# A change to a kernel

A Trainium2 kernel in raw Bass. Each change is traced through the code before it is run; then its result is given, and at the end why.

## The inputs

From the reference program:

~~~python
kernel_name = 'mk_flamingo_gated_d4_seqx_r8_6d53f1'
~~~

The reference program's inputs, by name, type and shape:

~~~text
x: float32 [16, 256, 128]
ctx_1024: float32 [16, 64, 128]
mask_Bx1xSxS2_ik1: int32 [16, 1, 256, 64]
g_xattn: float32 [4]
g_ffn: float32 [4]
L0_xattn_WQ: float32 [16, 128, 64]
L0_xattn_WK: float32 [16, 128, 64]
L0_xattn_WV: float32 [16, 128, 64]
L0_xattn_WO: float32 [1024, 128]
L0_ffn_weight: float32 [128, 128]
L0_ffn_bias: float32 [128]
L0_ffn_delta_w: float32 [128, 4]
L0_ffn_delta_act: float32 [1]
L1_xattn_Wv: float32 [8, 8]
L1_xattn_Wk: float32 [8, 8]
L1_xattn_Wq: float32 [8, 8]
L1_ffn_proj: float32 [128, 16]
L1_ffn_C1: float32 [16, 64]
L1_ffn_Win1: float32 [129, 64]
L1_ffn_Wout1: float32 [512, 64]
L1_ffn_C2: float32 [16, 64]
L1_ffn_Win2: float32 [513, 64]
L1_ffn_Wout2: float32 [128, 64]
L2_xattn_w_sim: float32 [384]
L2_xattn_b_sim: float32 [1]
L2_xattn_W_qv: float32 [512, 128]
L2_xattn_b_qv: float32 [128]
L2_ffn_input_ids: int32 [2, 64]
L2_ffn_gate_w: float32 [16, 128]
L2_ffn_gate_b: float32 [16]
L2_ffn_w13: float32 [16, 128, 128]
L2_ffn_w2: float32 [16, 128, 64]
L2_ffn_w13_s: float32 [128, 128]
L2_ffn_w2_s: float32 [128, 64]
L3_xattn_Wq: float32 [128, 128]
L3_xattn_bq: float32 [128]
L3_xattn_Wk: float32 [128, 128]
L3_xattn_bk: float32 [128]
L3_xattn_Wv: float32 [128, 128]
L3_xattn_bv: float32 [128]
L3_xattn_Wp: float32 [128, 128]
L3_xattn_bp: float32 [128]
L3_ffn_Wg: float32 [128, 8]
L3_ffn_W_in: float32 [8, 128, 512]
L3_ffn_W_out: float32 [8, 256, 128]
~~~

## The kernel

This version passes the check below. Parts that the changes do not touch are left out, as marked.

~~~python
import concourse.bass as bass
from concourse import mybir
from contextlib import ExitStack
class Steps:
    def __init__(self, eng, sem):
        self.eng, self.sem, self.n, self.base = eng, sem, 0, 0
    def __call__(self, ins):
        ins.then_inc(self.sem, 1)
        self.n += 1
        self.eng.wait_ge(self.sem, self.base + self.n)
    def loop(self, start, end, per, body):
        before = self.n
# ... lines 13 to 17 left out
def flamingo_stack(nc, A, out):
    f32, bf16, i32, u32 = mybir.dt.float32, mybir.dt.bfloat16, mybir.dt.int32, mybir.dt.uint32
    ALU, ACT, AX = mybir.AluOpType, mybir.ActivationFunctionType, mybir.AxisListType
    MUL, ADD, SUB, MAX, MIN = ALU.mult, ALU.add, ALU.subtract, ALU.max, ALU.min
    ds = bass.ds
    B, S, D, T = 16, 256, 128, 64
    NT = B * S // 128
    H, HD = 16, D // 16
    TPG = 4
    NG = NT // TPG
    BPG = TPG * 128 // S
    GW = TPG * 128
    HT = H * T
# ... lines 31 to 34 left out
    NE3, F3, TOP3 = 8, 256, 2
    CAP3 = -(-TOP3 * B * S * 5 // (4 * NE3))
    ROUND = 1.5 * 2 ** 22
    ctx = ExitStack()
    with ctx:
        def sb(name, shape, dt=f32):
            return ctx.enter_context(nc.sbuf_tensor(name, shape, dt))
# ... lines 42 to 48 left out
        mean, rstd = sb("mean", [128, NT]), sb("rstd", [128, NT])
        lnt = sb("lnt", [128, 4, NT])
        ctxT = sb("ctxT", [128, B * T])
        big_a, big_b = sb("big_a", [128, B * HT]), sb("big_b", [128, B * HT])
        att = sb("att", [128, 4 * HT])
# ... lines 54 to 57 left out
        xnT = sb("xnT", [128, 2, GW])
# ... lines 59 to 63 left out
        tg = sb("tg", [128, 8])
        ident = sb("ident", [128, 128])
# ... lines 66 to 68 left out
        tri, onesb = sb("tri", [128, 128], bf16), sb("onesb", [128, 128], bf16)
        negI = sb("negI", [128, HT // 2], bf16)
        sel = sb("sel", [128, 4 * T], bf16)
        msplit, msplitT = sb("msplit", [128, 2, 128], bf16), sb("msplitT", [128, S], bf16)
        head8 = sb("head8", [128, H // 2])
        causal = sb("causal", [2 * T, 128], bf16)
        ones = sb("ones", [1, 128])
# ... lines 76 to 82 stand in the diff
        deltas = sb("deltas", [128, 5])
        qsc = sb("qsc", [128, 2, 3, 16])
        wq0, wq0T = sb("wq0", [128, D]), sb("wq0T", [128, D])
        lg = sb("lg", [128, NT, E1])
        kconst = sb("kconst", [128, 3, E1])
        gateb = sb("gateb", [128, NE2])
        psum = ctx.enter_context(nc.psum_tensor("bank", [128, 8 * 512], f32))
        bank = [psum[:, 512 * i:512 * (i + 1)] for i in range(8)]
# ... lines 91 to 94 left out
        dve_step, pool_step = sem("dve_step"), sem("pool_step")
        ln_var, ln_root = sem("ln_var"), sem("ln_root")
        tables_done, pool_set = sem("tables_done"), sem("pool_set")
# ... lines 98 to 125 left out
        front_sems = Front()
# ... lines 127 to 129 left out
        keys_mm, keys_evac = sem("keys_mm"), sem("keys_evac")
# ... lines 131 to 148 left out
        T3, F3S = NG, {"xn": NG + 3, "xT": 2 * NG, "xT_evac": 2 * NG, "lg": 2 * NG}
        dma_second = [sem(f"dma_second{n}") for n in range(2)]
        SLOTTED, RETURNED = 16 * NT, 16 * NT + 16 * NE3 * CAP3 // 128
# ... lines 152 to 158 left out
        ROW_L0, ROW_QV, ROW_P = range(3)
# ... lines 160 to 168 left out
        def scratch(store, at, parts, *shape):
            n = 1
            for k in shape:
                n *= k
            v = store[0:parts, at:at + n]
            names = " ".join("abcd"[:len(shape)])
            return v.rearrange(f"p ({names}) -> p {names}", **dict(zip("abcd", shape))) if len(shape) > 1 else v
# ... lines 176 to 181 left out
        wg3 = late(128, NE3)
# ... lines 183 to 205 left out
        cT, comb2 = scratch(att, 3584, 64, 128), scratch(att, 3712, 128, NE2, TPG)
        dz2, left2, on2 = (scratch(att, 3776 + 64 * k, 128, TPG, NE2) for k in range(3))
        mx82, small2 = scratch(att, 3968, 128, TPG, 8), scratch(att, 4000, 128, 2, TPG)
        ST3 = CAP3 // 128
# ... lines 210 to 216 stand in the diff
        xs = scratch(big_a, 0, 128, NE3, ST3, W3)
        yt = scratch(big_a, 0, 128, TOP3, NT * D)
        xsT, ga, hf = scratch(big_b, 0, 128, 2, GW), scratch(big_b, 1024, 128, 3, GW), scratch(big_b, 10240, 128, 2, 2, GW)
        mx83, ix83 = scratch(big_b, 2560, 128, NT, 8), scratch(big_b, 2816, 128, NT, 8).bitcast(u32)
        onehot = big_b[:, 3072:3328].bitcast(bf16).rearrange("p (k e t) -> p k e t", k=TOP3, e=NE3)
        idx2, slots3 = scratch(big_b, 3328, 128, TOP3, NT), scratch(big_b, 3392, 128, TOP3, NT).bitcast(i32)
        rank = scratch(big_b, 3456, 128, TOP3 * NE3 * TPG + NE3)
        kept, place = scratch(big_b, 3528, 128, TOP3, NE3, TPG), scratch(big_b, 3592, 128, TOP3, NE3, TPG)
        room, origin = scratch(big_b, 3656, 128, TOP3, NE3), scratch(big_b, 3672, 128, TOP3, NE3)
        counts = big_b[:, 3688:3704].bitcast(bf16).rearrange("p (n c) -> p n c", n=2)
        packed = scratch(big_b, 3704, 128, TOP3, TPG)
        token, slot_no = scratch(big_b, 3712, 128, NT).bitcast(i32), scratch(big_b, 3744, 128, ST3).bitcast(i32)
# ... lines 229 to 234 stand in the diff
        mask_int = big_a[:, 0:B * S].bitcast(i32)
        notmask = big_a[:, B * S:B * S * 3 // 2].bitcast(bf16).rearrange("p (b s) -> p b s", b=B)
        pT = att[:, 0:2 * HT].rearrange("p (i c s) -> p i c s", i=4, c=2)
        qT = vals[:, 4:8, :].rearrange("p (n a) d -> p n (a d)", n=2)
        SETTLED, FIRST_NORMED, FIRST_SIMILAR = NT - TPG, 3 * TPG, 5 * TPG
# ... lines 240 to 257 left out
        def _(sp):
# ... lines 259 to 267 left out
            for half in range(2):
                sp.dma_start(causal[T * half:T * half + T, :], A["causal"]).then_inc(dma_const, 16)
                sp.dma_start(negI[64 * half:64 * half + 64, :], A["negI"][:, 0:HT // 2]).then_inc(dma_const, 16)
            for r in range(4):
                for part in range(2):
                    at = 32 * r + 8 * part
                    sp.dma_start(spread8[at:at + 8, :], A["spread3"][0:8, 0:HT // 2]).then_inc(dma_const, 16)
                    at = 32 * r + 4 * part
                    sp.dma_start(sel[at:at + 4, :], A["spread3"][0:4, 0:4 * T]).then_inc(dma_const, 16)
            sp.dma_start(x[:, TPG:NT, :], A["x"][:, TPG:NT, :]).then_inc(dma_x, 16)
# ... lines 278 to 284 stand in the diff
            sp.wait_ge(pool_set, 1)
            sp.dma_start(rows3.rearrange("(p a r) c -> p a (r c)", p=128, r=8),
                         blank.rearrange("p r c -> p (r c)").unsqueeze(1).broadcast_to([128, ST3 * NE3 // 8, 8 * W3])
                         ).then_inc(dma_fill, 16)
            sp.dma_start(outs3.rearrange("(p r) d -> p r d", p=128),
                         blank[:, 0, 0:D].unsqueeze(1).broadcast_to([128, TOP3 * NT, D])).then_inc(dma_fill, 16)
            sp.wait_ge(layer_done, 1)
            for k in range(2):
                sp.dma_start(ctxN[T * k:T * k + T], A["ctxN"].rearrange("t (g k) d -> t k g d", k=2)[:, k]).then_inc(dma_w[1], 16)
# ... lines 294 to 300 left out
            for g in range(NG):
                sp.wait_ge(e.cT_evac, g + 1)
                sp.dma_start(gates2[g].rearrange("e (t p) -> (e t) p", p=128), cT).then_inc(dma_gates, 16)
                if g > 1:
                    sp.wait_ge(e.act, (NC2 - 1) * (g - 1))
                sp.wait_ge(dma_gates, 16 * (g + 1))
                if g == 1:
                    sp.wait_ge(dma_gb[1], 32)
                for chunks, done in ((slice(0, FIRST2), dma_gb_first), (slice(FIRST2, SECOND2), dma_gb[1]),
                                     (slice(SECOND2, 8), dma_gb[0])) if g == 0 else ((slice(0, 8), dma_gb[g % 2]),):
                    for half in range(2):
                        one = gates2[g].rearrange("(c h) n -> h c n", h=2)[half, chunks]
                        sp.dma_start(gb[64 * half:64 * half + 64, g % 2, chunks],
# ... lines 314 to 320 stand in the diff
                             ).then_inc(dma_span[n], 16)
            sp.wait_ge(dma_slots, RETURNED)
            for n in range(5):
                groups = [g for g in range(NG) if RETURN_OF[g] == n]
                columns = slice(groups[0] * GW, (groups[-1] + 1) * GW)
                for k in range(TOP3):
                    rows_k = outs3[k * B * S:(k + 1) * B * S].rearrange("(p t) d -> p (t d)", p=128)
                    sp.dma_start(yt[:, k, columns], rows_k[:, columns]).then_inc(dma_span[n], 16)
            for g in range(NG):
                sp.wait_ge(k3.added, g + 1)
# ... lines 331 to 333 left out
        def _(pe):
# ... lines 335 to 357 left out
            def layer1_key(n):
# ... lines 359 to 362 left out
                src = ctxT[:, n * 512:(n + 1) * 512] if n < 2 else keys_mid[n % 2]
# ... lines 364 to 470 left out
            def narrow_attention(L, s, G, down2=None):
# ... lines 472 to 512 left out
                def turned(b):
# ... lines 514 to 518 left out
                    for c in range(2):
                        for i in range(4):
                            rows_i, at = slice(32 * i, 32 * i + 32), 256 * (i % 2) + 128 * c
# ... lines 522 to 537 left out
                def shift(b):
                    pe.wait_ge(s.nmT_evac, t0 + b + 1)
# ... lines 540 to 545 left out
                def values(b):
                    if wide:
# ... lines 548 to 553 stand in the diff
                    mm.then_inc(s.v, 1)
                def weighted(b):
                    pe.wait_ge(s.v_evac, t0 + b + 1)
                    if b:
                        pe.wait_ge(s.y, t0 + b)
                    pe.wait_ge(s.exp, 2 * t0 + 2 * b + 2)
# ... lines 560 to 564 left out
                def output_tokens(b):
                    pe.wait_ge(s.o_evac, t0 + b + 1)
                    for j in range(2):
                        for c in range(2):
                            dst = bank[7][:, j * S:(j + 1) * S].rearrange("p (i c e) -> p i c e", i=4, c=2)[:, :, c]
                            mm = nc.tensor.transpose(dst, oF[:, c, j * 128:(j + 1) * 128], ident[:, :])
                    mm.then_inc(s.oT, 1)
# ... lines 572 to 633 stand in the diff
                    natural(0, 1)
                    turned(0)
# ... lines 636 to 655 left out
                def layer3():
# ... lines 657 to 672 left out
                    for b in range(B):
# ... lines 674 to 690 left out
                        if b:
                            projected(b - 1)
# ... lines 693 to 706 stand in the diff
                    layer1()
            def similarity_row():
# ... lines 709 to 789 left out
                def logits(g):
                    pe.wait_ge(front_sems.xT_evac, g + 1)
                    if g > 1:
                        pe.wait_ge(front_sems.lg_evac, g - 1)
                    at = 6 + g % 2 if g < NG - 1 else 6
                    if g == NG - 1:
                        pe.wait_ge(front_sems.lg_evac, g)
                    for j in range(TPG):
                        t = TPG * g + j
                        mm = nc.tensor.matmul(bank[at][:, j * E1:(j + 1) * E1], xnT_all[:, t * 128:(t + 1) * 128], proj1,
                                              start=True, stop=True)
                    mm.then_inc(front_sems.lg, 1)
# ... lines 802 to 878 left out
            def similarity_steps():
# ... lines 880 to 945 left out
                def turns(features2, logits2, gate_transpose2, up2):
                    for g in range(NG):
# ... lines 948 to 965 left out
                        attended(g)
                        weight_transposes(g)
# ... lines 968 to 973 stand in the diff
                    up2(0)
                    outputs_own(NG - 1)
# ... lines 976 to 981 left out
            def layer3_keys(n):
                if n:
                    pe.wait_ge(r_o_read, NG)
# ... lines 985 to 998 stand in the diff
                def logits(g):
                    pe.wait_ge(front_sems.xT_evac, F2S["xT_evac"] + g + 1)
                    for j in range(TPG):
                        t = TPG * g + j
                        mm = nc.tensor.matmul(bank[7][:, j * NE2:(j + 1) * NE2], xnT_all[:, t * 128:(t + 1) * 128], gatewT,
                                              start=True, stop=True)
                    mm.then_inc(front_sems.lg, 1)
                def gate_transpose(g):
                    pe.wait_ge(e.routed, g + 1)
                    nc.tensor.transpose(bank[7][0:64, 0:128], comb2.rearrange("p e t -> p (e t)"), ident[:, :]).then_inc(e.cT, 1)
# ... lines 1009 to 1113 left out
        def _(act):
# ... lines 1115 to 1208 left out
            def narrow_attention(L, s, scale):
                wide, t0 = L == 3, 0 if L == 1 else B
# ... lines 1211 to 1218 left out
                def maxima_evac(b):
                    act.wait_ge(s.nmT, t0 + b + 1)
                    nmT = bank[4][:, 0:128] if wide else bank[6][:, S:S + 128]
                    nc.scalar.copy(msplitT[:, :], nmT.bitcast(bf16)).then_inc(s.nmT_evac, 1)
                def exponentials(b):
                    act.wait_ge(s.shifted, t0 + b + 1)
                    for half in range(2):
                        nc.scalar.activation(pT[:, 2 * half:2 * half + 2].rearrange("p i c s -> p (i c s)"),
                                             psum[:, 1024 * half:1024 * (half + 1)], ACT.Exp, scale=scale).then_inc(s.exp, 1)
                def output_evac(b):
                    act.wait_ge(s.o, t0 + b + 1)
# ... lines 1230 to 1245 stand in the diff
                    if b == 0:
                        nc.scalar.activation(warm[:, 1:2], ones[0:1, 0:1], ACT.Exp)
# ... lines 1248 to 1252 left out
                for b in range(B):
# ... lines 1254 to 1259 left out
                    if wide and b:
                        turned_evac(b - 1)
# ... lines 1262 to 1270 stand in the diff
                for n in range(2):
                    act.wait_ge(m.rb, n + 1)
# ... lines 1273 to 1278 left out
            def quantised_ffn():
                def norms(g):
# ... lines 1281 to 1283 left out
                    for j in range(TPG):
                        t = TPG * g + j
                        ins = nc.scalar.activation(unrounded[:, g % 2, j], x[:, t], ACT.Identity, bias=lnt[:, 2, t:t + 1],
                                                   scale=rstd[:, t:t + 1])
                    ins.then_inc(q_normed, 1)
                def masks(k):
# ... lines 1290 to 1293 left out
                    nc.scalar.activation(notmask.rearrange("p b s -> p (b s)")[:, part], big_a[:, part], ACT.Relu,
                                         scale=-1.0, bias=1.0).then_inc(masked, 1)
# ... lines 1296 to 1369 left out
            def layer3_keys(n):
                act.wait_ge(keys_mm, (5, 7)[n])
                nc.scalar.activation(khat[:, n * 512:(n + 1) * 512], bank[(5, 7)[n]][:, :], ACT.Identity,
# ... lines 1373 to 1379 stand in the diff
            def similarity_attention():
                nc.scalar.activation(warm[:, 3:4], ones[0:1, 0:1], ACT.Exp)
                for g in range(NG):
# ... lines 1383 to 1391 left out
                    nc.scalar.copy(p4T, bank[2][:, 0:S]).then_inc(m.pT_evac, 1)
                    if g + 1 < NG:
# ... lines 1394 to 1399 stand in the diff
                    nc.scalar.copy(xnT_all[:, g * GW:(g + 1) * GW], bank[7][:, :]).then_inc(front_sems.xT_evac, 1)
                def scores(g):
                    act.wait_ge(front_sems.lg, F2S["lg"] + g + 1)
                    nc.scalar.activation(lg[:, TPG * g:TPG * g + TPG, :], bank[7][:, 0:TPG * NE2].rearrange(
                        "p (j e) -> p j e", j=TPG), ACT.Sigmoid).then_inc(front_sems.lg_evac, 1)
# ... lines 1405 to 1427 left out
            def experts3():
# ... lines 1429 to 1436 left out
                def features(q):
# ... lines 1438 to 1486 left out
        def _(pool):
# ... lines 1488 to 1493 left out
            def attention_norms(n, s):
                t0 = (n - 1) * B
                if n == 2:
                    pool.wait_ge(stats_ready, 8)
                for b in range(1 if n == 1 else 0, B):
# ... lines 1499 to 1510 left out
                    if n == 2:
                        pool.wait_ge(s.xn, t0 + b + 1)
                        tiles = x[:, 2 * b:2 * b + 2, :]
                        nc.gpsimd.tensor_tensor(tiles, tiles, pbias3[:, :].unsqueeze(1).broadcast_to([128, 2, D]),
# ... lines 1515 to 1522 stand in the diff
                    blocks = [v.rearrange("p j (n k) -> p (j n) k", k=32) for v in (unrounded[:, g % 2], xn[:, 1])]
                    nc.gpsimd.tensor_tensor(blocks[1], blocks[0], qsc[:, g % 2, 1, :].unsqueeze(2).broadcast_to([128, 16, 32]),
# ... lines 1525 to 1602 left out
                        pool.wait_ge(front_sems.xT, F2S["xT"] + g - 1)
# ... lines 1604 to 1626 left out
            def blank_rows():
                step(nc.gpsimd.memset(blank, 0.0))
                nc.gpsimd.memset(blank[:, :, ID], float(NOWHERE)).then_inc(pool_set, 1)
# ... lines 1630 to 1634 left out
            def to_slots(i, first):
                if not first:
                    pool.wait_ge(k3.slots, i + 1)
# ... lines 1638 to 1646 stand in the diff
            def from_slots():
                for q, (ex, start, n) in enumerate(CHUNKS3):
                    pool.wait_ge(e.o_read, e3["o_read"] + q + 1)
                    pool.wait_ge(k3.numbered, LOAD_OF[q] + 1)
                    for i in range(start, start + n):
                        nc.gpsimd.indirect_dma_start(
                            outs3, bass.IndirectOffsetOnAxis(numbers3[:, ex, i:i + 1].bitcast(u32), 0), xs[:, ex, i, 0:D], None,
                            bounds_check=TOP3 * B * S - 1, oob_is_err=False).then_inc(dma_slots, 16)
# ... lines 1655 to 1661 left out
            pool.wait_ge(tables_done, 1)
# ... lines 1663 to 1668 left out
            similarity_norms()
            norms_and_keys()
# ... lines 1671 to 1677 stand in the diff
        def _(dve):
            step = Steps(dve, dve_step)
            tensor_scalar, tensor_tensor, stt = (nc.vector.tensor_scalar, nc.vector.tensor_tensor,
# ... lines 1681 to 1683 left out
            def fold_weights():
                for n in range(1, 8, 2):
                    dve.wait_ge(kernel0_mm, n + 1)
                    dve.wait_ge(kernel0_evac, n)
                    src = bank[n][:, :]
# ... lines 1689 to 1733 left out
            def residual(n, t, o, out_read, count, tiles=1, statistics=True):
                view = x[:, ds(t, tiles), :]
                gate = tg[:, n // 2 + 4 * (n % 2):n // 2 + 4 * (n % 2) + 1]
                stt(view, o.rearrange("p (j d) -> p j d", d=D), gate, view, MUL, ADD).then_inc(out_read, 1)
                dve.wait_ge(out_read, count)
                if statistics:
                    token_statistics(t, tiles)
            def token_statistics(t, tiles):
                for j in range(tiles):
                    nc.vector.bn_stats(stats[:, ds(t + j, 1), :].rearrange("p a k -> p (a k)"),
                                       x[:, ds(t + j, 1), :].rearrange("p a d -> p (a d)"))
# ... lines 1745 to 1837 left out
            def narrow_attention(L, s, last_output):
                wide, t0 = L == 3, 0 if L == 1 else B
                n = 2 if L == 1 else 6
                heads = "p (k a e) -> p k a e"
                def maxima(b, j):
                    dve.wait_ge(s.nat, 2 * t0 + 2 * b + j + 1)
                    nc.vector.tensor_reduce(nmax[:, j], psum[:, 2048:3072].rearrange("p (h t) -> p h t", t=T),
                                            AX.X, MAX, negate=True).then_inc(s.free, 1)
                def split(b):
                    dve.wait_ge(s.free, 2 * t0 + 2 * b + 2)
                    both = nmax.rearrange("p j (i h) -> p (j i) h", h=4)
                    parts = msplit.rearrange("p j (i e) -> p (j i) e", e=32)
                    step(nc.vector.tensor_copy(parts[:, :, 0:4], both))
                    tensor_tensor(parts[:, :, 4:8], both, parts[:, :, 0:4], SUB).then_inc(s.split, 1)
                def values(b):
# ... lines 1853 to 1858 stand in the diff
                        dst = vz[rows_a, b % 2, :, 9 * a:9 * a + HD]
                        if wide:
# ... lines 1861 to 1864 left out
                    ins.then_inc(s.v_evac, 1)
                def output(b):
                    dve.wait_ge(s.oT, t0 + b + 1)
# ... lines 1868 to 1870 left out
                    tensor_tensor(y.rearrange("p j (k a d) -> p (j k) a d", a=2, d=HD), o[:, :, :, 0:HD],
                                  sums.unsqueeze(3).broadcast_to([128, 16, 2, HD]), MUL).then_inc(s.y, 1)
                def added(b):
                    tiles = x[:, 2 * b:2 * b + 2, :]
                    dve.wait_ge(s.y, t0 + b + 1)
                    step(stt(tiles, y[:, :, :], tg[:, 1:2], tiles, MUL, ADD))
                    token_statistics(2 * b, 2)
# ... lines 1878 to 1884 stand in the diff
                def constants():
                    number = kconst[:, 2, 0:NE3]
# ... lines 1887 to 1897 stand in the diff
                    step(ins)
                    for t in (2 * c, 2 * c + 1):
# ... lines 1900 to 1931 stand in the diff
                    maxima(0, 0)
                    last_output(NG - 1)
# ... lines 1934 to 1967 left out
                def layer3():
# ... lines 1969 to 1973 left out
                    rest = slice(SETTLED, NT)
                    for b in range(B):
# ... lines 1976 to 1981 left out
                        if b == 1:
                            dve.wait_ge(layer_done, 7)
# ... lines 1984 to 1993 stand in the diff
                        if b == 0:
                            token_statistics(SETTLED, TPG)
                            nc.vector.drain().then_inc(layer_done, 1)
                        if b == 1:
                            first_root(rest)
                            better_root(rest)
# ... lines 2000 to 2032 stand in the diff
                else:
                    layer1()
# ... lines 2035 to 2072 left out
                def wide(self, v):
                    return v.unsqueeze(2).broadcast_to([128, NT // 4, E1])
# ... lines 2075 to 2280 left out
            def experts2(last_output):
# ... lines 2282 to 2337 left out
                for n in range(LAG + 1, NC2 * NG):
# ... lines 2339 to 2360 left out
                    if g == NG - 1 and c == LAG + 1:
                        first_root(slice(0, SETTLED))
                        better_root(slice(0, SETTLED))
# ... lines 2364 to 2369 stand in the diff
                step(tensor_scalar(v, variance, LN_EPS, None, ADD))
                step(tensor_scalar(r.bitcast(i32), v.bitcast(i32), -0.5, float(0x5f3759df), MUL, ADD))
                for _ in range(3):
# ... lines 2373 to 2375 left out
            def gates3():
                newton_root(deviation, var3, tmp3, xw[:, :, VAR])
                by_tile = lambda v: v.rearrange("p t k -> p k t")
                first = mx83[:, :, 0:1]
# ... lines 2380 to 2483 left out
        "spread3": np.tile(np.repeat(np.eye(16), 64, axis=1), (3, 1)).astype(bf),
# ... lines 2485 to 2529 left out
~~~

## The check

Each version is built for the chip and then run in the instruction-level simulator with its race detector on. The run must end, and the outputs must be finite and agree with the reference within bounds. A version can fail by a data race, a semaphore race, a deadlock, NaN or inf, wrong values, a read of memory that it has not written, or a refusal by the build. The simulator fills memory that was never written with NaN and refuses most reads of bytes that still belong to an earlier tile. The race detector takes semaphore waits and drains, with what follows from them, as order. Queue order serves between TensorE's matmuls and transposes, except in the row-tile case below; on another engine it does not order a compute instruction's write after an earlier compute instruction's read, whatever the distance. It also counts as data races, when nothing orders them, two engines on one PSUM bank and 32-partition quadrant, reads included; two matmuls from different row tiles of one tiling mode into one bank and quadrant; and two Pool instructions in which different Q7 cores both read or both write the same 16 partitions, the cores being counted from each operand's start partition. A wait on an engine's compute instruction covers its earlier compute instructions. Most reads of SBUF or PSUM bytes last written under another tensor's name are refused, padding included.

## Change 1, to the kernel above

~~~diff
--- before.py
+++ after.py
@@ -76,7 +76,8 @@
         warm = sb("warm", [1, 8])
         rows = sb("rows", [1, 4, D])
         wblk = sb("wblk", [128, 3, D])
-        wp3 = sb("wp3", [128, D])
+        wp3x = sb("wp3x", [128, D + 8])
+        wp3 = wp3x[:, 0:D]
         vbias3, pbias3 = sb("vbias3", [128, D]), sb("pbias3", [128, D])
         colb = sb("colb", [128, 8])
         khat = sb("khat", [128, B * T])
@@ -210,7 +211,9 @@
         CHUNKS3 = [(ex, i, n) for ex in range(NE3) for i, n in (
             ((0, TPG), (TPG, 3), (ST3 - 3, 3)) if ex < NE3 - 1 else ((0, 3), (3, 3), (ST3 - TPG, TPG)))]
         NOWHERE = 1 << 20
-        NB3 = NT // TPG
+        ROUTED3 = [(TPG * i, TPG) for i in range(NT // TPG)]
+        NB3 = len(ROUTED3)
+        SECONDS = [sum(16 * n for _, n in ROUTED3[i % 2:i + 1:2]) for i in range(NB3)]
         rows3 = nc.dram_tensor("expert_rows", (NE3 * CAP3, W3), f32).ap()
         outs3 = nc.dram_tensor("expert_outs", (TOP3 * B * S, D), f32).ap()
         blank = big_b[:, region3:region3 + 8 * W3].rearrange("p (r c) -> p r c", c=W3)
@@ -229,6 +232,9 @@
         slot_f, numbers3 = scratch(big_b, 3754, 128, ST3), scratch(big_b, 3764, 128, NE3, ST3).bitcast(i32)
         second, gate3 = scratch(big_b, 3844, 128, NE3, ST3), scratch(big_b, 3924, 128, TOP3, NT)
         deviation, var3, tmp3 = (lnt[:, k] for k in range(3))
+        spread3 = lnt[:, 1]
+        PX = D + NE3
+        wp3T, gate_row = scratch(att, 2600, 128, D + 1), rows[:, 3, 0:NE3]
         pr, small3 = scratch(att, 0, 128, NT, NE3 + TOP3), scratch(att, 384, 128, 8, TOP3, NT)
         limits = scratch(att, 896, 128, NE3, NT)
         slot_var, slot_root, slot_tmp, slot_shift = (scratch(att, 1920 + 80 * k, 128, NE3, ST3) for k in range(4))
@@ -278,7 +284,7 @@
             sp.dma_start(wblk[:, :, :], A["blk1"]).then_inc(dma_blk, 16)
             for k, (dst, src) in enumerate(((deltas, "deltas"), (kconst, "kconst"), (rows, "rows"), (colb, "colb"),
                                             (gateb, "gateb"), (vbias3, "vbias3"), (wq0, "wq0"), (wp3, "wp3"))):
-                sp.dma_start(dst[:], A[src]).then_inc(dma_late, 16)
+                sp.dma_start(dst[:] if src != "wp3" else dst, A[src]).then_inc(dma_late, 16)
             sp.wait_ge(keys_evac, 2 * H)
             for dst, src in early:
                 sp.dma_start(dst, src).then_inc(dma_w[0], 16)
@@ -314,7 +320,7 @@
                                      one.unsqueeze(0).broadcast_to([64] + list(one.shape))).then_inc(done, 16)
             sp.wait_ge(dma_slots, SLOTTED)
             for n in range(2):
-                sp.wait_ge(dma_second[n], SLOTTED // 2)
+                sp.wait_ge(dma_second[n], max(SECONDS[n::2]))
             for n, (start, end, low, high) in enumerate(LOADS):
                 sp.dma_start(xs[:, start:end, low:high],
                              rows3[start * CAP3:end * CAP3].rearrange("(e p i) c -> p e i c", p=128, i=ST3)[:, :, low:high]
@@ -548,6 +554,9 @@
                         pe.wait_ge(s.free, 2 * t0 + 2 * b + 2)
                     elif b:
                         pe.wait_ge(s.exp, 2 * b - 1)
+                    for j in range(2 if wide else 0):
+                        nc.tensor.matmul(bank[5][:, 472 + j * NE3:472 + (j + 1) * NE3], xnT[:, b % 2, j * 128:(j + 1) * 128],
+                                         wg3, start=True, stop=True)
                     for a in range(2):
                         mm = nc.tensor.matmul(bank[5 if wide else 0][64 * a:64 * a + 64, 0:128], ctxT[:, b * T:(b + 1) * T], wblk[:, 2],
                                               start=True, stop=True)
@@ -572,62 +581,41 @@
                 def output_features(b):
                     pe.wait_ge(s.y, t0 + b + 1)
                     pe.wait_ge(s.q_evac, min(b + 4, B))
-                    if b and b < B - 1:
-                        pe.wait_ge(s.p_read, b)
-                        for j in range(2):
-                            nc.tensor.transpose(bank[6][:, j * 128:(j + 1) * 128], x[:, 2 * (b - 1) + j], ident[:, :])
                     for j in range(2):
                         mm = nc.tensor.transpose(bank[6][:, S + j * 128:S + (j + 1) * 128], y[:, j], ident[:, :])
                     mm.then_inc(s.yT, 1)
                 def projection(b):
+                    both = bank[5][:, 128:128 + 2 * PX].rearrange("p (j c) -> p j c", j=2)
                     for j in range(2):
-                        dst = bank[5][:, 128 + j * 128:128 + (j + 1) * 128]
-                        mm = nc.tensor.matmul(dst, xnT[:, 1, S + j * 128:S + (j + 1) * 128], wp3[:, :],
-                                              start=True, stop=True)
-                    mm.then_inc(s.p, 1)
-                def logits(features, dst):
-                    for j in range(2):
-                        mm = nc.tensor.matmul(dst[:, j * NE3:(j + 1) * NE3], features[:, j * 128:(j + 1) * 128], wg3,
-                                              start=True, stop=True)
-                    mm.then_inc(front_sems.lg, 1)
+                        nc.tensor.matmul(both[:, j], xnT[:, 1, S + j * 128:S + (j + 1) * 128], wp3x[:, :],
+                                         start=True, stop=False, skip_group_check=True)
+                    nc.tensor.matmul(both[:, :, D:PX], ones[:, :], gate_row.unsqueeze(1).broadcast_to([1, 2, NE3]),
+                                     start=False, stop=True, skip_group_check=True).then_inc(s.p, 1)
                 def ranks(i, dst):
                     pe.wait_ge(k3.marked, i + 1)
-                    marks = onehot[:, :, :, TPG * i:TPG * i + TPG]
-                    view = dst[:, 0:64].rearrange("p (k e t) -> p k e t", k=TOP3, e=NE3)
+                    first, n = ROUTED3[i]
+                    marks = onehot[:, :, :, first:first + n]
+                    pairs = TOP3 * NE3
+                    view = dst[:, 0:pairs * n].rearrange("p (k e t) -> p k e t", k=TOP3, e=NE3)
                     nc.tensor.matmul(view, tri[:, :], marks, start=True, stop=False, skip_group_check=True)
-                    for t in range(TPG - 1):
-                        nc.tensor.matmul(view[:, :, :, t + 1:TPG], onesb[:, :],
-                                         marks[:, :, :, t:t + 1].broadcast_to([128, TOP3, NE3, TPG - 1 - t]),
-                                         start=False, stop=i == 0 and t == TPG - 2, skip_group_check=True)
+                    for t in range(n - 1):
+                        nc.tensor.matmul(view[:, :, :, t + 1:n], onesb[:, :],
+                                         marks[:, :, :, t:t + 1].broadcast_to([128, TOP3, NE3, n - 1 - t]),
+                                         start=False, stop=i == 0 and t == n - 2, skip_group_check=True)
                     if i:
-                        nc.tensor.matmul(dst[:, 0:64].rearrange("p (c t) -> p c t", t=TPG), onesb[:, :],
-                                         counts[:, (i - 1) % 2].unsqueeze(2).broadcast_to([128, TOP3 * NE3, TPG]),
+                        nc.tensor.matmul(dst[:, 0:pairs * n].rearrange("p (c t) -> p c t", t=n), onesb[:, :],
+                                         counts[:, (i - 1) % 2].unsqueeze(2).broadcast_to([128, pairs, n]),
                                          start=False, stop=True, skip_group_check=True)
-                    nc.tensor.matmul(dst[:, 64:72], onesb[:, :], counts[:, i % 2, 0:NE3], start=True, stop=True,
+                    nc.tensor.matmul(dst[:, pairs * n:pairs * n + NE3], onesb[:, :], counts[:, i % 2, 0:NE3], start=True, stop=True,
                                      skip_group_check=True).then_inc(k3.ranks, 1)
                 def projected(b):
                     pe.wait_ge(s.yT_evac, b + 1)
-                    if b and b < B - 1:
-                        logits(xnT[:, 0, S:2 * S], bank[5][:, 456:472])
-                    if b > 2 and b % 2 and b < B - 1:
-                        ranks((b - 3) // 2, bank[5][:, 384:456])
+                    if b and b % 2 == 0:
+                        ranks((b - 2) // 2, bank[5][:, 400:472])
                     projection(b)
-                def added_features(b):
-                    pe.wait_ge(s.p_read, b + 1)
-                    for j in range(2):
-                        mm = nc.tensor.transpose(bank[1][:, j * 128:(j + 1) * 128], x[:, 2 * b + j], ident[:, :])
-                    mm.then_inc(front_sems.xT, 1)
-                def added_logits(dst):
-                    pe.wait_ge(front_sems.xT_evac, F3S["xT_evac"] + 1)
-                    logits(xnT[:, 0, S:2 * S], dst)
-                def last_features():
-                    pe.wait_ge(s.p_read, B)
-                    for j in range(2):
-                        mm = nc.tensor.transpose(bank[0][:, j * 128:(j + 1) * 128], x[:, NT - 2 + j], ident[:, :])
-                    mm.then_inc(front_sems.xT, 1)
-                def last_logits():
-                    pe.wait_ge(front_sems.xT_evac, F3S["xT_evac"] + 2)
-                    logits(xnT[:, 0, 0:S], bank[2][:, 0:16])
+                def projected_last():
+                    pe.wait_ge(s.yT_evac, B)
+                    projection(B - 1)
                 def layer1():
                     to_features(1)
                     values(0)
@@ -693,14 +681,9 @@
                         if b + 1 < B:
                             shift(b + 1)
                     output_tokens(B - 1)
-                    added_features(B - 2)
-                    ranks(NB3 - 2, bank[2][:, 384:456])
                     output_features(B - 1)
-                    added_logits(bank[4][:, 0:16])
-                    projected(B - 1)
-                    last_features()
-                    last_logits()
-                    ranks(NB3 - 1, bank[3][:, 384:456])
+                    projected_last()
+                    ranks(NB3 - 1, bank[3][:, 0:72])
                 if wide:
                     layer3()
                 else:
@@ -968,6 +951,8 @@
                         pooled(g)
                         if g + 1 < NG:
                             similarities(g + 1)
+                        if g == 1:
+                            layer3_products()
                     logits2(0)
                     outputs_attended(NG - 1)
                     pe.wait_ge(m.sub, NG)
@@ -985,14 +970,21 @@
                 nc.tensor.matmul(bank[(5, 7)[n]][:, :], wblk[:, 0], ctxT[:, n * 512:(n + 1) * 512],
                                  start=True, stop=True).then_inc(keys_mm, 1)
             def layer3_gates():
-                nc.tensor.matmul(bank[4][:, 0:NE3], y[:, 0], wg3, start=True, stop=True).then_inc(keys_mm, 1)
+                nc.tensor.matmul(bank[4][:, 0:NE3], y[:, 0], wg3, start=True, stop=True)
+                pe.wait_ge(dma_late, 8 * 16)
+                nc.tensor.transpose(bank[4][:, 128:256], wp3, ident[:, :])
+                nc.tensor.matmul(bank[4][:, 256:257], rows[:, ROW_P, :], ones[:, 0:1], start=True, stop=True).then_inc(keys_mm, 1)
+            def layer3_products():
+                pe.wait_ge(keys_evac, 2 * H + 7)
+                nc.tensor.matmul(bank[7][:, 0:NE3], wp3T[:, 0:D], wg3, start=True, stop=True)
+                nc.tensor.matmul(bank[7][0:1, NE3:2 * NE3], wp3T[:, D:D + 1], wg3, start=True, stop=True).then_inc(keys_mm, 1)
             def experts2(similarity_turns):
                 def features(g):
                     pe.wait_ge(front_sems.xn, F2S["xn"] + g + 1)
                     if g:
                         pe.wait_ge(e.cT_evac, g)
                     else:
-                        pe.wait_ge(keys_evac, 2 * H + 7)
+                        pe.wait_ge(keys_evac, 2 * H + 8)
                     for j in range(TPG):
                         mm = nc.tensor.transpose(bank[7][:, j * 128:(j + 1) * 128], xn[:, g % 2, j], ident[:, :])
                     mm.then_inc(front_sems.xT, 1)
@@ -1230,16 +1222,7 @@
                     nc.scalar.copy(oF.rearrange("p c s -> p (c s)"), bank[7]).then_inc(s.o_evac, 1)
                 def turned_evac(b):
                     act.wait_ge(s.yT, b + 1)
-                    if b and b < B - 1:
-                        nc.scalar.copy(xnT[:, :, S:2 * S], bank[6].rearrange("p (n s) -> p n s", n=2)).then_inc(s.yT_evac, 1)
-                    else:
-                        nc.scalar.copy(xnT[:, 1, S:2 * S], bank[6][:, S:2 * S]).then_inc(s.yT_evac, 1)
-                def added_features():
-                    act.wait_ge(front_sems.xT, F3S["xT"] + 1)
-                    nc.scalar.copy(xnT[:, 0, S:2 * S], bank[1][:, 0:S]).then_inc(front_sems.xT_evac, 1)
-                def last_features():
-                    act.wait_ge(front_sems.xT, F3S["xT"] + 2)
-                    nc.scalar.copy(xnT[:, 0, 0:S], bank[0][:, 0:S]).then_inc(front_sems.xT_evac, 1)
+                    nc.scalar.copy(xnT[:, 1, S:2 * S], bank[6][:, S:2 * S]).then_inc(s.yT_evac, 1)
                 for b in range(2):
                     if b or wide:
                         feature_evac(b)
@@ -1262,9 +1245,7 @@
                     if b + 1 < B:
                         maxima_evac(b + 1)
                 if wide:
-                    added_features()
                     turned_evac(B - 1)
-                    last_features()
                     act.wait_ge(k3.softmax, 1)
                     nc.scalar.activation(pr, pr, ACT.Exp).then_inc(k3.softmax, 1)
             def similarity_row():
@@ -1373,7 +1354,13 @@
                                      bias=colb[:, COL_BK:COL_BK + 1]).then_inc(keys_evac, 1)
             def layer3_gates():
                 act.wait_ge(keys_mm, 6)
-                nc.scalar.copy(wg3, bank[4][:, 0:NE3]).then_inc(keys_evac, 1)
+                nc.scalar.copy(wg3, bank[4][:, 0:NE3])
+                nc.scalar.copy(wp3T, bank[4][:, 128:128 + D + 1]).then_inc(keys_evac, 1)
+            def layer3_products():
+                act.wait_ge(keys_mm, 8)
+                act.wait_ge(tables_done, 1)
+                nc.scalar.activation(wp3x[:, D:PX], bank[7][:, 0:NE3], ACT.Copy, scale=tg[:, 3:4])
+                nc.scalar.activation(gate_row, bank[7][0:1, NE3:2 * NE3], ACT.Copy, scale=tg[0:1, 3:4]).then_inc(keys_evac, 1)
             def similar_features(g):
                 act.wait_ge(m.xT, g + 1)
                 nc.scalar.copy(xnT[:, g % 2], bank[0][:, :]).then_inc(m.xT_evac, 1)
@@ -1394,6 +1381,8 @@
                         similar_features(g + 1)
                     if g == 0:
                         layer3_keys(1)
+                    if g == 1:
+                        layer3_products()
             def experts2():
                 def features(g):
                     act.wait_ge(front_sems.xT, F2S["xT"] + g + 1)
@@ -1515,8 +1504,8 @@
                                                 ADD).then_inc(biased, 1)
                         if b == 3:
                             row_numbers()
-                        if b > 7:
-                            to_slots(*divmod(b - 8, 2))
+                        if b > 6:
+                            to_slots(*divmod(b - 7, 2))
             def quantised_ffn():
                 for g in range(NG):
                     pool.wait_ge(q_rounded, g + 1)
@@ -1638,9 +1627,10 @@
                     if i == 0:
                         pool.wait_ge(dma_fill, 32)
                 elif i:
-                    pool.wait_ge(dma_second[(i - 1) % 2], 16 * TPG * ((i - 1) // 2 + 1))
+                    pool.wait_ge(dma_second[(i - 1) % 2], SECONDS[i - 1])
                 k, done = (0, dma_slots) if first else (1, dma_second[i % 2])
-                for t in range(TPG * i, TPG * i + TPG):
+                start, n = ROUTED3[i]
+                for t in range(start, start + n):
                     nc.gpsimd.indirect_dma_start(
                         rows3, bass.IndirectOffsetOnAxis(slots3[:, k, t:t + 1].bitcast(u32), 0), xw[:, t, :], None,
                         bounds_check=NE3 * CAP3 - 1, oob_is_err=False).then_inc(done, 16)
@@ -1671,7 +1661,7 @@
             pool.wait_ge(dma_w[0], len(early) * 16)
             step(nc.gpsimd.tensor_scalar(pbias3[:, :], pbias3[:, :], tg[:, 3:4], None, MUL))
             attention_norms(2, narrow)
-            for n in range(B - 8, 2 * NB3):
+            for n in range(B - 7, 2 * NB3):
                 to_slots(*divmod(n, 2))
             from_slots()
         @block.vector
@@ -1853,6 +1843,9 @@
                     dve.wait_ge(s.v, t0 + b + 1)
                     if wide and b > 1:
                         dve.wait_ge(s.p, b - 1)
+                    if wide:
+                        tensor_tensor(lg[:, 2 * b:2 * b + 2, 0:NE3], bank[5][:, 472:488].rearrange("p (j e) -> p j e", j=2),
+                                      spread3[:, 2 * b:2 * b + 2].unsqueeze(2).broadcast_to([128, 2, NE3]), MUL)
                     v = bank[5 if wide else 0][:, 0:128].rearrange("p (k a d) -> p a k d", k=8, a=2)
                     for a in range(2):
                         rows_a = slice(64 * a, 64 * a + 64)
@@ -1878,7 +1871,12 @@
                 def projected(b):
                     dve.wait_ge(s.p, b + 1)
                     dve.wait_ge(biased, NG + b + 1)
-                    residual(n, 2 * b, bank[5][:, 128:128 + S], s.p_read, b + 1, tiles=2)
+                    dve.wait_ge(s.v_evac, t0 + b + 1)
+                    tiles, both = slice(2 * b, 2 * b + 2), bank[5][:, 128:128 + 2 * PX].rearrange("p (j c) -> p j c", j=2)
+                    step(tensor_tensor(lg[:, tiles, 0:NE3], lg[:, tiles, 0:NE3], both[:, :, D:PX], ADD))
+                    stt(x[:, tiles], both[:, :, 0:D], tg[:, 3:4], x[:, tiles], MUL, ADD).then_inc(s.p_read, 1)
+                    dve.wait_ge(s.p_read, b + 1)
+                    token_statistics(2 * b, 2)
                 def moments(b):
                     for t in (2 * b, 2 * b + 1):
                         nc.vector.bn_aggr(xw[:, t, MEAN:VAR + 1], stats[:, t])
@@ -1887,11 +1885,6 @@
                     nc.vector.memset(room[:, 0], float(CAP3))
                     tensor_scalar(origin[:, 0], number, float(CAP3), float(-NOWHERE), MUL, ADD)
                     step(tensor_scalar(origin[:, 1], number, float(CAP3), float(CAP3 - 1 - NOWHERE), MUL, ADD))
-                def take_logits(c, src):
-                    dve.wait_ge(front_sems.lg, F3S["lg"] + c + 1)
-                    if c + 2 < B:
-                        dve.wait_ge(s.p, c + 2)
-                    return nc.vector.tensor_copy(lg[:, 2 * c:2 * c + 2, 0:NE3], src.rearrange("p (j e) -> p j e", j=2))
                 def choices(c):
                     for t in (2 * c, 2 * c + 1):
                         ins = nc.vector.max(mx83[:, t], lg[:, t, 0:NE3])
@@ -1900,32 +1893,36 @@
                         ins = nc.vector.max_index(ix83[:, t], mx83[:, t], lg[:, t, 0:NE3])
                     step(ins)
                 def mark(i):
-                    tiles = slice(TPG * i, TPG * i + TPG)
-                    per_expert = [128, TOP3, NE3, TPG]
+                    start, n = ROUTED3[i]
+                    tiles = slice(start, start + n)
+                    per_expert = [128, TOP3, NE3, n]
                     step(nc.vector.tensor_copy(idx2[:, :, tiles], ix83[:, tiles, 0:TOP3].rearrange("p t k -> p k t")))
                     number = kconst[:, 2, 0:NE3].unsqueeze(1).unsqueeze(3).broadcast_to(per_expert)
                     step(tensor_tensor(onehot[:, :, :, tiles], idx2[:, :, tiles].unsqueeze(2).broadcast_to(per_expert),
                                        number, ALU.is_equal))
                     if i:
                         dve.wait_ge(k3.ranks, i)
-                    marks = onehot[:, :, :, 0:TPG * i + TPG].rearrange("p k e t -> p (k e) t")
+                    marks = onehot[:, :, :, 0:start + n].rearrange("p k e t -> p (k e) t")
                     with nc.allow_low_precision(reason="counts up to NT are exact in bfloat16"):
                         nc.vector.tensor_reduce(counts[:, i % 2], marks, AX.X, ADD).then_inc(k3.marked, 1)
                 def take_ranks(i, src):
                     dve.wait_ge(k3.ranks, i + 1)
-                    step(nc.vector.tensor_copy(rank, src))
+                    width = TOP3 * NE3 * ROUTED3[i][1] + NE3
+                    step(nc.vector.tensor_copy(rank[:, 0:width], src[:, 0:width]))
                 def slots(i):
-                    tiles = slice(TPG * i, TPG * i + TPG)
-                    wide = lambda v: v.unsqueeze(v.ndim).broadcast_to(list(v.shape) + [TPG])
-                    r = rank[:, 0:64].rearrange("p (k e t) -> p k e t", k=TOP3, e=NE3)
-                    tensor_tensor(place[:, 0], r[:, 0], wide(origin[:, 0]), ADD)
-                    tensor_tensor(place[:, 1], wide(origin[:, 1]), r[:, 1], SUB)
-                    step(tensor_scalar(room[:, 1], rank[:, 64:72], -1.0, float(CAP3), MUL, ADD))
-                    step(tensor_tensor(kept, r, wide(room), ALU.is_lt))
-                    step(tensor_tensor(kept, kept, onehot[:, :, :, tiles], MUL))
-                    step(tensor_tensor(kept, kept, place, MUL))
-                    step(nc.vector.tensor_reduce(packed, kept.rearrange("p k e t -> p k t e"), AX.X, ADD))
-                    step(tensor_scalar(slots3[:, :, tiles], packed, float(NOWHERE), None, ADD))
+                    start, n = ROUTED3[i]
+                    tiles, pairs = slice(start, start + n), TOP3 * NE3
+                    wide = lambda v: v.unsqueeze(v.ndim).broadcast_to(list(v.shape) + [n])
+                    r = rank[:, 0:pairs * n].rearrange("p (k e t) -> p k e t", k=TOP3, e=NE3)
+                    held, at = kept[:, :, :, 0:n], place[:, :, :, 0:n]
+                    tensor_tensor(at[:, 0], r[:, 0], wide(origin[:, 0]), ADD)
+                    tensor_tensor(at[:, 1], wide(origin[:, 1]), r[:, 1], SUB)
+                    step(tensor_scalar(room[:, 1], rank[:, pairs * n:pairs * n + NE3], -1.0, float(CAP3), MUL, ADD))
+                    step(tensor_tensor(held, r, wide(room), ALU.is_lt))
+                    step(tensor_tensor(held, held, onehot[:, :, :, tiles], MUL))
+                    step(tensor_tensor(held, held, at, MUL))
+                    step(nc.vector.tensor_reduce(packed[:, :, 0:n], held.rearrange("p k e t -> p k t e"), AX.X, ADD))
+                    step(tensor_scalar(slots3[:, :, tiles], packed[:, :, 0:n], float(NOWHERE), None, ADD))
                     nc.vector.drain().then_inc(k3.slots, 1)
                 def layer1():
                     middle, rest = slice(2 * TPG, SETTLED), slice(SETTLED, NT)
@@ -1984,10 +1981,10 @@
                             moments_of(rest)
                         if b == 2:
                             constants()
-                        if b > 2:
-                            choices(b - 3)
-                        if b > 3 and b % 2 == 0:
-                            mark((b - 4) // 2)
+                        if b > 1:
+                            choices(b - 2)
+                        if b > 2 and b % 2:
+                            mark((b - 3) // 2)
                         if b + 1 < B:
                             maxima(b + 1, 1)
                             split(b + 1)
@@ -2000,33 +1997,25 @@
                         if b == 2:
                             better_root(rest)
                             better_root(rest)
+                            step(tensor_tensor(spread3[:, rest], lnt[:, 3, rest], rstd[:, rest], MUL))
                             nc.vector.drain().then_inc(stats_ready, 1)
-                        if b > 4 and b % 2 and b < B - 1:
-                            slots((b - 5) // 2)
+                        if b > 3 and b % 2 == 0:
+                            slots((b - 4) // 2)
                         if b + 1 < B:
                             values(b + 1)
-                        if b > 1:
-                            take_logits(b - 2, bank[5][:, 456:472])
-                        if b > 3 and b % 2 == 0:
-                            take_ranks((b - 4) // 2, bank[5][:, 384:456])
-                        if b == B - 2:
-                            slots(NB3 - 3)
+                        if b > 2 and b % 2:
+                            take_ranks((b - 3) // 2, bank[5][:, 400:472])
                         if b:
                             projected(b - 1)
-                    choices(B - 3)
-                    mark(NB3 - 2)
+                    slots(NB3 - 2)
                     output(B - 1)
                     moments(B - 2)
-                    take_ranks(NB3 - 2, bank[2][:, 384:456])
-                    slots(NB3 - 2)
-                    step(take_logits(B - 2, bank[4][:, 0:16]))
                     choices(B - 2)
                     projected(B - 1)
-                    step(take_logits(B - 1, bank[2][:, 0:16]))
                     choices(B - 1)
                     mark(NB3 - 1)
                     moments(B - 1)
-                    take_ranks(NB3 - 1, bank[3][:, 384:456])
+                    take_ranks(NB3 - 1, bank[3][:, 0:72])
                     slots(NB3 - 1)
                 if wide:
                     layer3()
@@ -2364,6 +2353,7 @@
                     if g == NG - 1 and c == LAG + 2:
                         better_root(slice(0, SETTLED))
                         better_root(slice(0, SETTLED))
+                        step(tensor_tensor(spread3[:, 0:SETTLED], lnt[:, 3, 0:SETTLED], rstd[:, 0:SETTLED], MUL))
                         nc.vector.drain().then_inc(stats_ready, 1)
                 return output
             def newton_root(r, v, w, variance):
~~~

### Trace

1. Inventory, in diff order.
- Setup: `wp3x` [128,136], with `wp3` its first 128 columns.
- `ROUTED3`, `NB3`: the groups of tiles and their number; `SECONDS`: DMA semaphore targets.
- `spread3` = `lnt[:, 1]`, `PX` = 136, `wp3T` in `att`, `gate_row` in `rows[:, 3]`.
- sp: DMA destination of `wp3`; the `dma_second` targets.
- PE `values`: two logit matmuls into bank 5, columns 472:488.
- PE `projection`: 136-column outputs in bank 5, 128:400, plus a K=1 matmul for the bias. `ranks` moves to 400:472 and to even b. The logit and feature transposes go.
- PE tail: last ranks in bank 3, 0:72. `layer3_gates` and `layer3_products` use banks 4 and 7, `keys_mm` and `keys_evac`.
- ACT: shorter `turned_evac`, new evacuations, two functions removed.
- Pool: scatters one turn earlier, waits through `SECONDS`.
- DVE: `lg` made in `values` and `projected`; `take_logits` removed; choices, marks, ranks and slots one turn earlier; `spread3` written after the roots.

2. Columns of bank 5. v is 0:128; `both` is 128 + 2·136 = 400; ranks 400:472 is 64 + 8 = 72 wide; logits 472:488. All lie below 512 and are disjoint.

3. Scatter counts. NT = 32, so `ROUTED3` has 8 entries of 4 tiles. `SECONDS` = 64, 64, 128, 128, ..., 256, 256. For i = 1 the wait is 64 on `dma_second[0]`; for i = 7 it is `SECONDS[6]` = 256. The sp wait is 256, equal to SLOTTED // 2 = 512 / 2. Pool runs n = 0..8 for b = 7..15, then `range(9, 16)`: all 16 calls, each once.

4. Key semaphores. `keys_mm` 5, 6, 7 are keys 0, gates, keys 1; the products make 8, which ACT awaits. PE's `layer3_products` waits for `keys_evac` 2H + 7, and layer-3 keys 1 are evacuated at g = 0, before the products at g = 1. Experts then wait for 2H + 8. The two ACT writes share one increment on the second, and a wait on it covers the earlier. The eight loads printed give `dma_late` 128 = 8·16.

5. Who writes the new operands? `wp3T` columns 0:129 come from bank 4, 128:257: the transpose fills 128:256 and `rows[:, ROW_P, :]` times one fills column 256. `wp3x[:, 128:136]` and `gate_row` come from bank 7. The row store is overwritten after PE has waited for the loads. Other users of `att` at 2600 are partly left out and stay undecided.

6. DVE routing order. `choices(b - 2)` at b = 2..15 covers 0..13, and 14 and 15 follow. `mark(i)` at b = 2i + 3 has choices 0..2i + 1 behind it. `take_ranks(0)` at b = 3, `slots(0)` at b = 4; `slots(5)` at b = 14; `slots(6)` after the loop, before `take_ranks(7)`. `rank` is not overwritten early. PE's `ranks(i)` at `projected(2i + 2)`, called in turn 2i + 3, matches DVE's `take_ranks(i)` in turn 2i + 3.

7. Does DVE's read of bank 5 in `take_ranks` meet PE's writes of the projection in the same bank? PE runs
`ranks((b - 2) // 2, bank[5][:, 400:472])` and then at once `projection(b)`. The rank group increments `k3.ranks`; the projection has no wait of its own.
 Turn b = 3: DVE runs `values(4)` first, with `dve.wait_ge(s.p, b - 1)`, here `s.p` ≥ 3. That is the completion of `projection(2)`, so `take_ranks(0)` reads after it. Turn b = 9: `values(10)` waits for `s.p` ≥ 9, `projection(8)`; `take_ranks(3)` follows safely.
 The next PE write to bank 5, `values(b + 2)`, waits for `s.free` from `maxima(b + 2, 1)`, later on DVE than the read.

8. Last turn, b = 15. `if b + 1 < B` is false, so `values` is not called and its `s.p` wait vanishes. `if b > 2 and b % 2` is true: `take_ranks(6, bank[5][:, 400:472])` waits only for `k3.ranks` ≥ 7, then copies. On PE the same turn is `projected(14)`: `s.yT_evac` ≥ 15, `ranks(6)` giving `k3.ranks` 7, then two 136-column matmuls and the bias matmul into bank 5, all partitions. Nothing makes them wait for the DVE copy, and DVE's `s.p` ≥ 15 comes only in `projected(14)`, after the copy.

9. Could another wait close it? The old last turn called `take_logits(13, ...)`, whose `if c + 2 < B: dve.wait_ge(s.p, c + 2)` was `s.p` ≥ 15; the old `take_ranks` ran only in even turns, after `values`. The diff removes that function. The other DVE waits of turn 15: `mark(6)` needs `k3.ranks` ≥ 6, before `projection(14)`; `output` for 14 needs `s.oT`, which precedes `s.y`, `s.yT`, `s.yT_evac` and hence `projected(14)`. Waiting for `projection(14)` before `output(14)` has run would be a cycle. The printed tail from `values` to `projected` is contiguous and holds no `s.p` wait ahead of the copy. The Trainium skill's PSUM page says that a TensorE write and a VectorE read on one bank and quadrant collide even at disjoint columns. The accesses are therefore unordered and conflict.

10. Values: do the written-bits serve the new accumulation? Projection j = 0 has `start=True` on 128:264; j = 1 has `start=True` on 264:400 of the same bank. By the PSUM page the second start clears the bits of the whole 2 KiB bank on its quadrants. The third matmul, `start=False`, on `both[:, :, D:PX]` then overwrites columns 256:264 for j = 0 and adds only for j = 1. Even tiles' logits lose their attention part, so expert choice and gate weights are off. This is a second fault, seen only when outputs are compared.

11. Row tiles: the bias matmul has K = 1 and its predecessors K = 128, so they are not two row tiles of one tiling mode. That suspicion closes.

12. Ranking. The bank conflict between DVE's `take_ranks(6)` and PE's `projection(14)` is unordered on every schedule and is met during the run. The lost logits of step 10 would appear at the comparison, later. Forecast: a data race on bank 5 in the last turn of layer 3.

Verdict before the run: it fails with a data race (chance of passing: 4 in 100).

### Result

The version failed with a data race.

~~~text
PsumBankConflict: PSUM bank conflict (core 0): DVE READ(bank) and the earlier PE WRITE(bank) both use PSUM bank 5, partitions 0-31, and nothing orders them: the earlier instruction is PE instruction #3589 and engine DVE is only synchronized with PE instructions through #3587.
Prior Instruction I-5159 :  PE Matmult out=[dt.float32@bank_set+2824:[[4096, 128], [1, 136]]] in=[dt.float32@wp3x_set:[[136, 128], [1, 136]], dt.float32@xnT_set+896:[[1024, 128], [1, 128]]] start_tensor_calc=True stop_tensor_calc=False tile_size=(128, 128) tile_position=(0, 0) 
Current Instruction I-11958 : DVE TensorCopy wait:S[k_ranks]>=7 out=[dt.float32@big_b_set+3456:[[16384, 128], [1, 72]]] in=[dt.float32@bank_set+2960:[[4096, 128], [1, 72]]]  update:S[dve_step]++1
~~~

## Trying a fix

Step 8 found this: PE #3589 writes at 2824, bank 5 column 264, `projection(14)`; I-11958 reads from 2960, column 400, ordered only through #3587. DVE needs `s.p` ≥ 15 before the last `take_ranks`. Step 10's second start clears tile 0's bits; each bias should precede it.

~~~diff
--- before.py
+++ after.py
@@ -590,6 +590,7 @@
                         nc.tensor.matmul(both[:, j], xnT[:, 1, S + j * 128:S + (j + 1) * 128], wp3x[:, :],
                                          start=True, stop=False, skip_group_check=True)
-                    nc.tensor.matmul(both[:, :, D:PX], ones[:, :], gate_row.unsqueeze(1).broadcast_to([1, 2, NE3]),
-                                     start=False, stop=True, skip_group_check=True).then_inc(s.p, 1)
+                        mm = nc.tensor.matmul(both[:, j, D:PX], ones[:, :], gate_row,
+                                              start=False, stop=True, skip_group_check=True)
+                    mm.then_inc(s.p, 1)
                 def ranks(i, dst):
                     pe.wait_ge(k3.marked, i + 1)
@@ -2005,4 +2006,5 @@
                             values(b + 1)
                         if b > 2 and b % 2:
+                            dve.wait_ge(s.p, b)
                             take_ranks((b - 3) // 2, bank[5][:, 400:472])
                         if b:
~~~

In turn 15 the wait asks for `s.p` ≥ 15, which `projection(14)` supplies without needing the copy; DVE awaited the same count next, in `projected(14)`, so no cycle arises. Earlier odd turns repeat the wait of `values`. Each bias now adds before the next start clears the bank's bits, and `s.p` still rises once per projection. The remaining risk is the tail, not yet reached by the run, and logit values resting on left-out lines. Chance of passing: 85 in 100.

The patched version passed the check.

The run bears out the patched version as a whole: the bank 5 race is gone and the outputs agree, though it was not run on a chip. The wait cures the race; in earlier odd turns it repeats one already made. The copy that needs it is `take_ranks(6)`, the last one in the loop; `take_ranks(7)` follows the loop and reads bank 3. Only the bias of j = 0 has to precede the second start; the bias of j = 1 comes after it, as in the patch. No run tested the bias hunk alone. The patch gives up the single bias matmul for two, and any overlap of the copy in `take_ranks(6)` with `projection(14)`.

## Why change 1 failed

The Trainium skill's PSUM page decides both faults. A TensorE write and a VectorE read on one bank and quadrant at the same time collide even at disjoint columns; a chip then raises `PSUM_COLLISION` and can give wrong ranks. Before the change, the last turn held no `take_ranks` on bank 5, and its read of that bank in `take_logits(13, ...)` came after that function's own wait for `s.p` ≥ 15. Second, a start clears written-bits over the whole bank in the quadrants it writes, here all four, so a later `start=False` overwrites where it should add.

The trace in hindsight. The forecast of the race was right. Steps 7 to 9 decided it: the `s.p` wait sits in `values`, which the last turn skips, and in the deleted `take_logits`.

Step 9 is false in "the old `take_ranks` ran only in even turns": two more calls followed the loop, on banks 2 and 3. Only the bank 5 calls were in even turns, so the finding stands.

Step 7 is false in calling `values(b + 2)` the next PE write to bank 5: `maxima` reads `psum[:, 2048:3072]`, banks 4 and 5, so the score matmuls for b + 2 write bank 5 earlier. Their waits are on omitted lines; the patched version raised no complaint there, and no such matmuls remain for the last turn.

Step 10's second fault was never run by itself. It rests on the PSUM page and the printed order of the matmuls.

Step 5 left other users of `att` undecided on omitted lines; the patched version raised no complaint there.

To carry over. When a change deletes a helper or moves a PSUM read to another turn, list the waits that protected the bank and redo the last trip, where a guard such as `if b + 1 < B` drops the call that carried one. Check the next access by another engine anywhere in that bank and the same 32-partition quadrants, not only in the columns read.
